# LSTM cell state moved into PSUM, and PE keep-busy matmuls moved into the spare half of the next gate bank, with two fill banks

A Trainium2 kernel in Tile, reviewed for correctness before it was run.

## The reference

~~~python
import numpy as np
import jax
import jax.numpy as jnp
def _softmax(x, axis=-1):
    return jax.nn.softmax(x, axis=axis)
def _gelu(x):
    return jax.nn.gelu(x, approximate=True)
def _silu(x):
    return jax.nn.silu(x)
def _sigmoid(x):
    return jax.nn.sigmoid(x)
def _layernorm(x, axis=-1, eps=1e-05):
    m = jnp.mean(x, axis=axis, keepdims=True)
    v = jnp.var(x, axis=axis, keepdims=True)
    return (x - m) / jnp.sqrt(v + eps)
def _scatter_add(tgt, idx, src, axis=0):
    return tgt.at[idx].add(src)
def _segment_sum(src, seg, n):
    return jax.ops.segment_sum(src, seg, n)
kernel_name = 'mk_cond_resid_d2_seqx_r4_da0455'
def setup_inputs(seed: int=0):
    np.random.seed(seed)
    _w = jnp.asarray
    def _rec_inputs():
        import jax
        import jax.numpy as jnp
        _rk = jax.random.key(seed)
        x = -0.000125 + 0.9999 * jax.random.normal(jax.random.fold_in(_rk, 1), (2, 1024, 256), jnp.float32)
        _lenS = 1024 - jax.random.randint(jax.random.fold_in(_rk, 7), (2,), 0, max(1, 1024 // 4) + 1, jnp.int32)
        _lenS2 = 1024 - jax.random.randint(jax.random.fold_in(_rk, 8), (2,), 0, max(1, 1024 // 4) + 1, jnp.int32)
        cond_1024 = -0.00493535 + 1.00056 * jax.random.normal(jax.random.fold_in(_rk, 11), (2, 256), jnp.float32)
        return (x, cond_1024)
    x, cond_1024 = _rec_inputs()
    def _L0_cond_setup():
        import jax, jax.numpy as jnp
        import numpy as np
        import math
        N, T, D, H = (64, 128, 256, 256)
        key = jax.random.key(seed)
        k1, k2, k3, k4 = jax.random.split(key, 4)
        x = jax.random.normal(k1, (N, T, D), dtype=jnp.float32)
        h0 = jax.random.normal(k2, (N, H), dtype=jnp.float32)
        Wx = jax.random.normal(k3, (D, 4 * H), dtype=jnp.float32) / math.sqrt(D)
        Wh = jax.random.normal(k4, (H, 4 * H), dtype=jnp.float32) / math.sqrt(H)
        b = jnp.zeros((4 * H,), dtype=jnp.float32)
        return {'x': x, 'h0': h0, 'Wx': Wx, 'Wh': Wh, 'b': b}
    _L0_cond_all = _L0_cond_setup()
    _L0_cond_in = {k: v for k, v in _L0_cond_all.items() if k in ('Wx', 'Wh', 'b')}
    del _L0_cond_all
    def _L1_cond_setup():
        import jax, jax.numpy as jnp
        import numpy as np
        D_MODEL = 256
        D_FF = 1024
        N_EXPERTS = 8
        TOP_K = 2
        N_SHARED = 2
        B, T = (4, 512)
        key = jax.random.key(seed)
        ks = jax.random.split(key, 9)
        Hs = D_FF // 2
        Hr = D_FF // 4
        inp = {'x': jax.random.normal(ks[0], (B, T, D_MODEL), dtype=jnp.float32), 't_emb': jax.random.normal(ks[1], (B, D_MODEL), dtype=jnp.float32), 'W_router': 0.01 * jax.random.normal(ks[2], (N_EXPERTS, 2 * D_MODEL), dtype=jnp.float32), 'router_bias': jnp.zeros((N_EXPERTS,), dtype=jnp.float32), 's_w1': 0.02 * jax.random.normal(ks[3], (N_SHARED, Hs, D_MODEL), dtype=jnp.float32), 's_w3': 0.02 * jax.random.normal(ks[4], (N_SHARED, Hs, D_MODEL), dtype=jnp.float32), 's_w2': 0.02 * jax.random.normal(ks[5], (N_SHARED, D_MODEL, Hs), dtype=jnp.float32), 'r_w1': 0.02 * jax.random.normal(ks[6], (N_EXPERTS, Hr, D_MODEL), dtype=jnp.float32), 'r_w2': 0.02 * jax.random.normal(ks[7], (N_EXPERTS, D_MODEL, Hr), dtype=jnp.float32)}
        return inp
    _L1_cond_all = _L1_cond_setup()
    _L1_cond_in = {k: v for k, v in _L1_cond_all.items() if k in ('W_router', 'router_bias', 's_w1', 's_w3', 's_w2', 'r_w1', 'r_w2')}
    del _L1_cond_all
    return {'x': x, 'cond_1024': cond_1024, 'L0_cond_Wx': _L0_cond_in['Wx'], 'L0_cond_Wh': _L0_cond_in['Wh'], 'L0_cond_b': _L0_cond_in['b'], 'L1_cond_W_router': _L1_cond_in['W_router'], 'L1_cond_router_bias': _L1_cond_in['router_bias'], 'L1_cond_s_w1': _L1_cond_in['s_w1'], 'L1_cond_s_w3': _L1_cond_in['s_w3'], 'L1_cond_s_w2': _L1_cond_in['s_w2'], 'L1_cond_r_w1': _L1_cond_in['r_w1'], 'L1_cond_r_w2': _L1_cond_in['r_w2']}
def reference(x, cond_1024, L0_cond_Wx, L0_cond_Wh, L0_cond_b, L1_cond_W_router, L1_cond_router_bias, L1_cond_s_w1, L1_cond_s_w3, L1_cond_s_w2, L1_cond_r_w1, L1_cond_r_w2):
    import jax
    import jax.numpy as jnp
    def _L0_cond_ref(x, h0, Wx, Wh, b):
        import jax, jax.numpy as jnp
        import numpy as np
        import math
        N, T, D, H = (64, 128, 256, 256)
        Hdim = h0.shape[1]
        c0 = jnp.zeros_like(h0)
        xW = jnp.einsum('ntd,dk->tnk', x, Wx) + b
        def step(carry, xw_t):
            prev_h, prev_c = carry
            a = xw_t + prev_h @ Wh
            i = jax.nn.sigmoid(a[:, :Hdim])
            f = jax.nn.sigmoid(a[:, Hdim:2 * Hdim])
            o = jax.nn.sigmoid(a[:, 2 * Hdim:3 * Hdim])
            g = jnp.tanh(a[:, 3 * Hdim:])
            next_c = f * prev_c + i * g
            next_h = o * jnp.tanh(next_c)
            return ((next_h, next_c), next_h)
        _, hs = jax.lax.scan(step, (h0, c0), xW)
        return jnp.transpose(hs, (1, 0, 2))
    def _L1_cond_ref(x, t_emb, W_router, router_bias, s_w1, s_w3, s_w2, r_w1, r_w2):
        import jax, jax.numpy as jnp
        import numpy as np
        D_MODEL = 256
        D_FF = 1024
        N_EXPERTS = 8
        TOP_K = 2
        N_SHARED = 2
        B, T = (4, 512)
        Bn, Tn, C = x.shape
        N = Bn * Tn
        x_flat = x.reshape(N, C)
        t_flat = jnp.broadcast_to(t_emb[:, None, :], (Bn, Tn, C)).reshape(N, C)
        shared_out = jnp.zeros_like(x_flat)
        for e in range(N_SHARED):
            h = jax.nn.silu(x_flat @ s_w1[e].T) * (x_flat @ s_w3[e].T)
            shared_out = shared_out + h @ s_w2[e].T
        shared_out = shared_out / N_SHARED
        router_in = jnp.concatenate([x_flat, t_flat], axis=-1)
        s = jax.nn.sigmoid((router_in @ W_router.T).astype(jnp.float32))
        sel_scores = s + router_bias
        _, topk_idx = jax.lax.top_k(sel_scores, TOP_K)
        s_sel = jnp.take_along_axis(s, topk_idx, axis=1)
        denom = jnp.sum(s_sel, axis=1, keepdims=True)
        gates = jnp.where(denom > 1e-09, s_sel / (denom + 1e-09), 1.0 / TOP_K).astype(x.dtype)
        gates_full = jnp.sum(jax.nn.one_hot(topk_idx, N_EXPERTS, dtype=x.dtype) * gates[..., None], axis=1)
        routed_out = jnp.zeros_like(x_flat)
        for e in range(N_EXPERTS):
            h = jax.nn.gelu(x_flat @ r_w1[e].T, approximate=False)
            routed_out = routed_out + h @ r_w2[e].T * gates_full[:, e:e + 1]
        out = (shared_out + routed_out) / (N_SHARED + TOP_K)
        return out.reshape(Bn, Tn, C)
    x = x + _L0_cond_ref(x, cond_1024, L0_cond_Wx, L0_cond_Wh, L0_cond_b)
    x = x + _L1_cond_ref(x, cond_1024, L1_cond_W_router, L1_cond_router_bias, L1_cond_s_w1, L1_cond_s_w3, L1_cond_s_w2, L1_cond_r_w1, L1_cond_r_w2)
    return x
_drawn_inputs = setup_inputs
def setup_inputs(seed=0):
    import zlib
    import numpy as np
    out = dict(_drawn_inputs(seed))
    spreads = {'L0_cond_b': (0.0, 0.1), 'L1_cond_router_bias': (0.0, 0.737)}
    factors = {'cond_1024': 8.0,
     'L1_cond_W_router': 8.0,
     'L1_cond_s_w1': 8.0,
     'L1_cond_s_w3': 8.0,
     'L1_cond_s_w2': 8.0,
     'L1_cond_r_w1': 5.933,
     'L1_cond_r_w2': 5.759}
    for name, (base, spread) in spreads.items():
        noise = np.random.default_rng([zlib.crc32(name.encode()), seed]).standard_normal(out[name].shape)
        drawn = base * np.exp(spread * noise) if base else spread * noise
        out[name] = jnp.asarray(drawn.astype(out[name].dtype))
    for name, factor in factors.items():
        out[name] = (out[name] * factor).astype(out[name].dtype)
    return out
~~~

## The kernel before

This version passed the check below.

~~~python
from collections import deque
from contextlib import ExitStack
import concourse.bass as bass
import concourse.tile as tile
from concourse import mybir
from concourse.masks import make_identity
from concourse._compat import with_exitstack
F32 = mybir.dt.float32
BF16 = mybir.dt.bfloat16
AF = mybir.ActivationFunctionType
ALU = mybir.AluOpType
AX = mybir.AxisListType
PSUM = bass.MemoryType.PSUM
P = 128
N = 2
T = 1024
D = 256
K = D // P
Q = 4
ROWS = P // Q
TB = ROWS // N
E = 8
HR = 256
NS = 2
HS = 512
TOP_K = 2
GROUPS = [128] * 7 + [64] * 2
FILL_BANKS = 3
ROOM = 4
OUT_SCALE = 1.0 / (NS + TOP_K)
RSQRT2 = 0.7071067811865476
BLOCKS = [(0, 0, 0, 128), (0, 1, 0, 64), (1, 0, 0, 128), (0, 1, 64, 128), (1, 1, 0, 128)]
class Fill:
    def __init__(self):
        self.pe, self.act, self.dve = deque(), deque(), deque()
        self.step = 0
        self.banks = FILL_BANKS
    def add(self, queue, cost, fn, lag):
        queue.append((self.step + lag, cost, fn))
    def to_act(self, cost, fn, lag=0):
        self.add(self.act, cost, fn, lag)
    def to_dve(self, cost, fn, lag=1):
        self.add(self.dve, cost, fn, lag)
    def run(self, queue, budget):
        while queue and queue[0][0] <= self.step and queue[0][1] <= budget:
            _, cost, fn = queue.popleft()
            budget -= cost
            fn()
    def run_pe(self, count):
        done = 0
        while done < count and self.pe and self.pe[0][0] <= self.banks:
            opens, fn = self.pe.popleft()
            self.banks -= opens
            fn()
            done += 1
        return done
    def let_go(self):
        self.banks += 1
@with_exitstack
def lstm_moe_kernel(
    ctx: ExitStack,
    tc: tile.TileContext,
    xT: bass.AP,
    condT: bass.AP,
    wx: bass.AP,
    wh: bass.AP,
    b: bass.AP,
    wrT: bass.AP,
    rbias: bass.AP,
    s_w1T: bass.AP,
    s_w3T: bass.AP,
    s_w2T: bass.AP,
    r_w1T: bass.AP,
    r_w2T: bass.AP,
    out: bass.AP,
):
    nc = tc.nc
    const = ctx.enter_context(tc.tile_pool(name="const", bufs=1))
    wx_sb = const.tile([P, K, 4 * D], F32, name="wx_sb")
    wh_sb = const.tile([P, K, 4 * D], F32, name="wh_sb")
    cond_sb = const.tile([P, K, N], F32, name="cond_sb")
    xT_sb = const.tile([P, K, T, N], F32, name="xT_sb")
    b_sb = const.tile([P, 4 * D], F32, name="b_sb")
    one_sb = const.tile([P, ROWS], F32, name="one_sb")
    nc.vector.memset(b_sb, 0.0)
    nc.vector.memset(one_sb, 0.0)
    nc.vector.memset(one_sb[0:1, :], 1.0)
    xT_v = xT.rearrange("(k p) t n -> p k t n", p=P)
    nc.sync.dma_start(out=b_sb[0:1, :], in_=b)
    nc.sync.dma_start(out=cond_sb, in_=condT.rearrange("(k p) n -> p k n", p=P))
    for k in range(K):
        nc.sync.dma_start(out=wx_sb[:, k, :], in_=wx[k * P : (k + 1) * P, :])
        nc.scalar.dma_start(out=wh_sb[:, k, :], in_=wh[k * P : (k + 1) * P, :])
    for q in range(4):
        for k in range(K):
            cols = slice(q * T // 4, (q + 1) * T // 4)
            nc.sync.dma_start(out=xT_sb[:, k, cols, :], in_=xT_v[:, k, cols, :])
    wr_sb = const.tile([P, 2 * K, E], F32, name="wr_sb")
    rb_sb = const.tile([P, E], F32, name="rb_sb")
    w1_sb = const.tile([P, K, NS * HS], F32, name="w1_sb")
    w3_sb = const.tile([P, K, NS * HS], F32, name="w3_sb")
    w2_sb = const.tile([P, NS * HS // P, D], F32, name="w2_sb")
    r1_sb = const.tile([P, K, E * HR], F32, name="r1_sb")
    r2_sb = const.tile([P, E * HR // P, D], F32, name="r2_sb")
    nc.sync.dma_start(out=wr_sb, in_=wrT.rearrange("(k p) e -> p k e", p=P))
    nc.sync.dma_start(out=rb_sb, in_=rbias.to_broadcast([P, E]))
    nc.sync.dma_start(out=w1_sb, in_=s_w1T.rearrange("(k p) f -> p k f", p=P))
    nc.sync.dma_start(out=w3_sb, in_=s_w3T.rearrange("(k p) f -> p k f", p=P))
    nc.sync.dma_start(out=w2_sb, in_=s_w2T.rearrange("(c p) d -> p c d", p=P))
    nc.sync.dma_start(out=r1_sb, in_=r_w1T.rearrange("(k p) f -> p k f", p=P))
    nc.sync.dma_start(out=r2_sb, in_=r_w2T.rearrange("(c p) d -> p c d", p=P))
    SHARED = OUT_SCALE / NS
    ident = const.tile([P, P], F32, name="ident")
    make_identity(nc, ident)
    ident_s = const.tile([P, P], F32, name="ident_s")
    nc.vector.tensor_scalar(ident_s, ident, 1.0 / SHARED, None, ALU.mult)
    rev = const.tile([P, E], F32, name="rev")
    nc.gpsimd.iota(
        rev,
        pattern=[[-1, E]],
        base=E,
        channel_multiplier=0,
        allow_small_or_imprecise_dtypes=True,
    )
    x2T = const.tile([P, K, T, N], F32, name="x2T")
    gates_ps = ctx.enter_context(tc.tile_pool(name="gates_ps", bufs=2, space=PSUM))
    fill_ps = ctx.enter_context(tc.tile_pool(name="fill_ps", bufs=FILL_BANKS, space=PSUM))
    stepp = ctx.enter_context(tc.tile_pool(name="step", bufs=3))
    stepsp = ctx.enter_context(tc.tile_pool(name="steps", bufs=2))
    hidden = ctx.enter_context(tc.tile_pool(name="hidden", bufs=1))
    work = ctx.enter_context(tc.tile_pool(name="work", bufs=3))
    route = ctx.enter_context(tc.tile_pool(name="route", bufs=2))
    fill = Fill()
    busy_ps = ctx.enter_context(tc.tile_pool(name="busy_ps", bufs=1, space=PSUM))
    busy_w = const.tile([P, P], BF16, name="busy_w")
    busy_x = const.tile([P, 512], BF16, name="busy_x")
    nc.vector.memset(busy_w, 1.0)
    nc.vector.memset(busy_x, 1.0)
    busy = busy_ps.tile([P, 512], F32, name="busy")
    cond_lg = const.tile([P, E], F32, name="cond_lg")
    x2 = x2T.rearrange("p k t n -> p k (t n)")
    out_tn = out.rearrange("n t d -> t n d")
    def condition_scores():
        cond_b = const.tile([P, K, P // N, N], F32, name="cond_b")
        nc.vector.tensor_copy(
            cond_b, cond_sb.unsqueeze(2).to_broadcast([P, K, P // N, N])
        )
        lg = fill_ps.tile([P, 2, 256], F32, name="ps_f")[:, :, :E]
        for k in range(K):
            nc.tensor.matmul(
                lg[:, 0, :], cond_b[:, k].rearrange("p s n -> p (s n)"), wr_sb[:, K + k, :],
                start=(k == 0), stop=(k == K - 1),
            )
        nc.vector.tensor_copy(cond_lg, lg[:, 0, :])
    def experts(t0, S):
        W = N * S
        NT = W // P
        mov = [x2[:, k, N * t0 : N * t0 + W] for k in range(K)]
        st = {}
        def lhs(k, i):
            return toks(mov[k], i)
        def toks(a, i):
            return a[:, i * P : (i + 1) * P]
        def scores(i):
            if i == 0:
                st["lg"] = fill_ps.tile([P, 2, 256], F32, name="ps_f")[:, :, :E]
            for k in range(K):
                nc.tensor.matmul(
                    st["lg"][:, i, :], lhs(k, i), wr_sb[:, k, :],
                    start=(k == 0), stop=(k == K - 1),
                )
            if i == NT - 1:
                fill.to_dve(0.2, add_condition)
        def big(name):
            return route.tile([P, NT, E], F32, name=name)
        def small(name):
            return route.tile([P, NT], F32, name=name)
        def wide(a):
            return a.unsqueeze(2).to_broadcast([P, NT, E])
        def add_condition():
            st["z"] = big("z")
            nc.vector.tensor_add(
                st["z"], st["lg"][:, :NT, :], cond_lg.unsqueeze(1).to_broadcast([P, NT, E])
            )
            fill.let_go()
            fill.to_act(0.25, squash, lag=1)
        def squash():
            st["s"] = big("s")
            nc.scalar.activation(st["s"], st["z"], AF.Sigmoid)
            for fn in choose():
                fill.to_dve(0.18, fn)
        def choose():
            s = st["s"]
            rev_w = rev.unsqueeze(1).to_broadcast([P, NT, E])
            ops = []
            sel0 = big("sel")
            ops.append(lambda: nc.vector.tensor_tensor(
                sel0, s, rb_sb.unsqueeze(1).to_broadcast([P, NT, E]), ALU.add))
            sel = sel0
            hots = []
            for j in range(TOP_K):
                m, eq, pos = small(f"m{j}"), big(f"eq{j}"), big(f"pos{j}")
                first, hot = small(f"first{j}"), big(f"hot{j}")
                ops.append(lambda m=m, sel=sel: nc.vector.tensor_reduce(m, sel, AX.X, ALU.max))
                ops.append(lambda eq=eq, sel=sel, m=m: nc.vector.tensor_tensor(
                    eq, sel, wide(m), ALU.is_equal))
                ops.append(lambda pos=pos, eq=eq: nc.vector.tensor_tensor(pos, eq, rev_w, ALU.mult))
                ops.append(lambda first=first, pos=pos: nc.vector.tensor_reduce(
                    first, pos, AX.X, ALU.max))
                ops.append(lambda hot=hot, pos=pos, first=first: nc.vector.tensor_tensor(
                    hot, pos, wide(first), ALU.is_equal))
                hots.append(hot)
                if j + 1 < TOP_K:
                    left = big(f"left{j}")
                    ops.append(lambda left=left, hot=hot, sel=sel: nc.vector.scalar_tensor_tensor(
                        left, hot, -3.0e38, sel, ALU.mult, ALU.add))
                    sel = left
            hot, picked = big("hot"), big("picked")
            den, ok, den_e, rec = small("den"), small("ok"), small("den_e"), small("rec")
            rec_ok, even = small("rec_ok"), small("even")
            scaled, evened, gate = big("scaled"), big("evened"), big("gate")
            st["gate"] = gate
            g = OUT_SCALE / 2
            ops += [
                lambda: nc.vector.tensor_add(hot, hots[0], hots[1]),
                lambda: nc.vector.tensor_mul(picked, hot, s),
                lambda: nc.vector.tensor_reduce(den, picked, AX.X, ALU.add),
                lambda: nc.vector.tensor_scalar(ok, den, 1e-9, None, ALU.is_gt),
                lambda: nc.vector.tensor_scalar(den_e, den, 1e-9, None, ALU.add),
                lambda: nc.vector.reciprocal(rec, den_e),
                lambda: nc.vector.scalar_tensor_tensor(rec_ok, rec, g, ok, ALU.mult, ALU.mult),
                lambda: nc.vector.tensor_scalar(
                    even, ok, -g / TOP_K, g / TOP_K, ALU.mult, ALU.add),
                lambda: nc.vector.tensor_tensor(scaled, picked, wide(rec_ok), ALU.mult),
                lambda: nc.vector.tensor_tensor(evened, hot, wide(even), ALU.mult),
                lambda: nc.vector.tensor_add(gate, scaled, evened),
            ]
            return ops
        def up_product(ps, half, w, c, k):
            nc.tensor.matmul(
                ps[:, half, :W], w[:, k, c * P : (c + 1) * P], mov[k],
                start=(k == 0), stop=(k == K - 1), skip_group_check=True,
            )
        def shared_up(c, i):
            if i == 0:
                if c == 0:
                    st["h_s"] = hidden.tile([P, NS * HS // P, N * P], F32, name="h_s")
                st["up"] = fill_ps.tile([P, 2, 256], F32, name="ps_f")
            up_product(st["up"], i // K, w3_sb if i // K else w1_sb, c, i % K)
            if i == 2 * K - 1:
                ps = st["up"]
                fill.to_act(0.4, lambda: shared_act(c, ps))
        def shared_act(c, ps):
            sg = work.tile([P, N * P], F32, name="sg")
            nc.scalar.activation(sg[:, :W], ps[:, 0, :W], AF.Sigmoid)
            y = work.tile([P, N * P], F32, name="y")
            fill.to_dve(0.4, lambda: nc.vector.tensor_mul(y[:, :W], ps[:, 0, :W], sg[:, :W]))
            fill.to_dve(0.4, lambda: shared_gate(c, ps, y))
        def shared_gate(c, ps, y):
            nc.vector.tensor_mul(st["h_s"][:, c, :W], ps[:, 1, :W], y[:, :W])
            fill.let_go()
        def routed_up(c2, i):
            if i == 0:
                if c2 == 0:
                    st["h_r"] = hidden.tile([P, E * HR // P, N * P], F32, name="h_r")
                st["up"] = fill_ps.tile([P, 2, 256], F32, name="ps_f")
            up_product(st["up"], i // K, r1_sb, 2 * c2 + i // K, i % K)
            if i == 2 * K - 1:
                ps = st["up"]
                fill.to_act(0.65, lambda: routed_act(c2, ps))
        def routed_act(c2, ps):
            er = work.tile([P, 2, N * P], F32, name="er")
            nc.scalar.activation(er[:, :, :W], ps[:, :, :W], AF.Erf, scale=RSQRT2)
            for half in range(2):
                fill.to_dve(0.45, lambda half=half: routed_gate(c2, half, ps, er))
        def routed_gate(c2, half, ps, er):
            nc.vector.scalar_tensor_tensor(
                st["h_r"][:, 2 * c2 + half, :W], er[:, half, :W], 1.0, ps[:, half, :W],
                ALU.add, ALU.mult,
            )
            if half:
                fill.let_go()
        def shared_down(i, c):
            if c < 0:
                st["down"] = fill_ps.tile([P, 2, 256], F32, name="ps_f")
                x_kqj = st["down"][:, 0, :].rearrange("p (q k j) -> p k q j", q=Q, k=K)
                for k in range(K):
                    nc.tensor.matmul(
                        x_kqj[:, k], lhs(k, i), ident_s,
                        start=(k == 0), stop=False, skip_group_check=True,
                    )
                return
            last = c == NS * HS // P - 1
            nc.tensor.matmul(
                st["down"][:, 0, :], toks(st["h_s"][:, c, :], i), w2_sb[:, c, :],
                start=False, stop=last, skip_group_check=True,
            )
            if last:
                ps = st["down"]
                fill.to_dve(0.45, lambda: begin_sum(i, ps))
        def begin_sum(i, ps):
            st["acc", i] = work.tile([P, D], F32, name="acc")
            nc.vector.tensor_scalar(st["acc", i], ps[:, 0, :], SHARED, None, ALU.mult)
            fill.let_go()
        def routed_down(i, e2, j):
            if j == 0:
                st["down"] = fill_ps.tile([P, 2, 256], F32, name="ps_f")
            ps, half, h = st["down"], j // (HR // P), j % (HR // P)
            c = (2 * e2 + half) * (HR // P) + h
            nc.tensor.matmul(
                ps[:, half, :], toks(st["h_r"][:, c, :], i), r2_sb[:, c, :],
                start=(h == 0), stop=(h == HR // P - 1), skip_group_check=True,
            )
            if j == 2 * (HR // P) - 1:
                for half in range(2):
                    fill.to_dve(0.5, lambda half=half: add_expert(i, 2 * e2 + half, ps[:, half, :]))
        def add_expert(i, e, ps):
            acc = st["acc", i]
            nc.vector.scalar_tensor_tensor(
                acc, ps, st["gate"][:, i, e : e + 1], acc, ALU.mult, ALU.add
            )
            if e % 2:
                fill.let_go()
            if e == E - 1:
                t = t0 + i * (P // N)
                nc.sync.dma_start(out=out_tn[t : t + P // N], in_=acc)
        units = [(int(i == 0), lambda i=i: scores(i)) for i in range(NT)]
        for c in range(NS * HS // P):
            units += [(int(i == 0), lambda c=c, i=i: shared_up(c, i)) for i in range(2 * K)]
        for c2 in range(E * HR // P // 2):
            units += [(int(i == 0), lambda c2=c2, i=i: routed_up(c2, i)) for i in range(2 * K)]
        for i in range(NT):
            units += [
                (int(c < 0), lambda i=i, c=c: shared_down(i, c))
                for c in range(-1, NS * HS // P)
            ]
            for e2 in range(E // 2):
                units += [
                    (int(j == 0), lambda i=i, e2=e2, j=j: routed_down(i, e2, j))
                    for j in range(2 * (HR // P))
                ]
        fill.pe.extend(units)
    SLOT = K * ROWS
    DIAG = SLOT + N
    hs, diags = [], []
    for i in range(2):
        flat = const.tile([P, TB * DIAG], F32, name=f"h{i}")
        nc.gpsimd.memset(flat, 0.0)
        hs.append(flat[:, : TB * SLOT].rearrange("p (u k r) -> p u k r", k=K, r=ROWS))
        diags.append(flat.rearrange("p (u s) -> p u s", s=DIAG)[:, :, :SLOT])
    def h_at(t):
        return hs[t // TB % 2][:, t % TB]
    def h_cols(t):
        u = t % TB
        return h_at(t)[:, :, N * u : N * (u + 1)]
    def project(ps, grp, k):
        for m in range(K):
            for q in range(Q):
                cols = slice(q * D + m * P, q * D + (m + 1) * P)
                nc.tensor.matmul(
                    ps[m][q * ROWS : (q + 1) * ROWS],
                    one_sb if k < 0 else xT_sb[:, k, grp * TB : (grp + 1) * TB, :],
                    b_sb[:, cols] if k < 0 else wx_sb[:, k, cols],
                    start=(k < 0),
                    stop=False,
                    skip_group_check=True,
                )
    def gates_tile():
        tiles = [gates_ps.tile([P, 2, P], F32, name=f"ps{m}") for m in range(K)]
        return [[a[:, i] for a in tiles] for i in range(2)]
    def residual(grp, u0, u1):
        t0 = grp * TB - 1
        nc.gpsimd.tensor_add(
            x2T[:, :, t0 + u0 : t0 + u1, :],
            xT_sb[:, :, t0 + u0 : t0 + u1, :],
            diags[grp % 2][:, u0:u1].rearrange("p u (k r) -> p k u r", r=ROWS)[:, :, :, :N],
        )
    ends, e0 = {}, 0
    for S in GROUPS:
        ends[e0 + S - 1] = (e0, S)
        e0 += S
    assert e0 == T
    nc.vector.tensor_copy(h_cols(0), cond_sb)
    zero = const.tile([P, TB, K, N], F32, name="zero")
    nc.vector.memset(zero, 0.0)
    def results():
        flat = stepsp.tile([P, TB, K, 9 * N], F32, name="results")
        sgm = flat[:, :, :, : 6 * N].rearrange("p u m (a n z) -> p u m a n z", n=N, z=2)
        gf = flat[:, :, :, 6 * N : 8 * N].rearrange("p u m (n z) -> p u m n z", z=2)
        for m in range(K):
            nc.scalar.activation(sgm[:, :, m, 0, :, 0], zero[:, :, m], AF.Copy)
        return sgm, gf, flat[:, :, :, 8 * N :]
    nxt_results = results()
    c_prev = [stepp.tile([P, N, 2], F32, name=f"c{m}") for m in range(K)]
    for m in range(K):
        nc.vector.memset(c_prev[m], 0.0)
    nxt, nxt_turned = gates_tile()
    for k in range(-1, K):
        project(nxt, 0, k)
    condition_scores()
    due = 0
    for t in range(T):
        fill.step = t
        grp, u = divmod(t, TB)
        if u == 0:
            ps, turned = nxt, nxt_turned
            sgm, gf, tnh = nxt_results
        for k, m, c0, c1 in BLOCKS:
            for q in range(Q):
                nc.tensor.matmul(
                    ps[m][q * ROWS : (q + 1) * ROWS][:, c0:c1],
                    h_at(t)[:, k, :],
                    wh_sb[:, k, q * D + m * P + c0 : q * D + m * P + c1],
                    start=False,
                    stop=(u == TB - 1 and k == K - 1),
                    skip_group_check=True,
                )
        ahead = t + TB < T and u in (1, 6, 11)
        if ahead:
            if u == 1:
                nxt, nxt_turned = gates_tile()
            project(nxt, grp + 1, u // 5 - 1)
        left = max(1, due - t)
        done = fill.run_pe(-(-len(fill.pe) // left))
        for _ in range(ROOM - 2 * done - 2 * ahead):
            nc.tensor.matmul(busy, busy_w, busy_x, start=True, stop=True, skip_group_check=True)
        rows = slice(N * u, N * (u + 1))
        gT = [turned[m].rearrange("p (a r) -> p a r", r=ROWS) for m in range(K)]
        c_new = [stepp.tile([P, N, 2], F32, name=f"c{m}") for m in range(K)]
        seen = [stepp.tile([P, N], F32, name=f"seen{m}") for m in range(K)]
        def transpose(m):
            nc.vector.transpose(turned[m], ps[m])
        def squash(m):
            nc.scalar.activation(sgm[:, u, m, :, :, 1], gT[m][:, 0:3, rows], AF.Sigmoid)
            nc.scalar.activation(gf[:, u, m, :, 0], gT[m][:, 3, rows], AF.Tanh)
        def forget(m):
            nc.vector.tensor_mul(gf[:, u, m, :, 1], sgm[:, u, m, 1, :, 1], c_prev[m][:, :, 1])
        def cell(m):
            nc.vector.tensor_copy(seen[m], gf[:, u, m, :, 0])
            nc.vector.tensor_tensor_scan(
                c_new[m].rearrange("p n z -> p (n z)"),
                sgm[:, u, m, 0].rearrange("p n z -> p (n z)"),
                gf[:, u, m].rearrange("p n z -> p (n z)"),
                0.0, ALU.mult, ALU.add,
            )
        def squash_cell(m):
            nc.scalar.activation(tnh[:, u, m], c_new[m][:, :, 1], AF.Tanh)
        def output(m):
            nc.vector.tensor_mul(h_cols(t + 1)[:, m], sgm[:, u, m, 2, :, 1], tnh[:, u, m])
        for fn in (transpose, squash):
            for m in range(K):
                fn(m)
        for m in range(K):
            forget(m)
            cell(m)
            squash_cell(m)
        for m in range(K):
            output(m)
        if u == TB // 2 and t + TB < T:
            nxt_results = results()
        else:
            fill.run(fill.act, 1.0)
        c_prev = c_new
        if u == TB - 1:
            residual(grp, int(grp == 0 or t - TB in ends), TB)
        if t in ends:
            residual(grp + 1, 0, 1)
            if t == T - 1:
                drain(fill)
            t0, S = ends[t]
            experts(t0, S)
            due = t + S
        if u == TB // 2 and t > TB:
            met = stepp.tile([P, 1], F32, name="met")
            nc.vector.tensor_copy(met, x2T[:, 0, t - u - 2, :1])
        fill.run(fill.dve, 0.5)
    drain(fill)
def drain(fill):
    while fill.pe or fill.act or fill.dve:
        fill.step += 1
        fill.run_pe(4)
        fill.run(fill.act, 100.0)
        fill.run(fill.dve, 100.0)
def kernel(
    x,
    cond_1024,
    L0_cond_Wx,
    L0_cond_Wh,
    L0_cond_b,
    L1_cond_W_router,
    L1_cond_router_bias,
    L1_cond_s_w1,
    L1_cond_s_w3,
    L1_cond_s_w2,
    L1_cond_r_w1,
    L1_cond_r_w2,
):
    import numpy as np
    import concourse.bacc as bacc
    from concourse.bass_utils import run_bass_kernel_spmd
    def units(w):
        w = np.asarray(w)
        return w.reshape(Q, K, ROWS, -1).swapaxes(0, 1).reshape(w.shape)
    def gates(w):
        w = np.asarray(w)
        return w.reshape(-1, 4, Q, K, ROWS).transpose(0, 2, 3, 1, 4).reshape(w.shape)
    def up(w):
        return units(np.asarray(w).transpose(2, 0, 1).reshape(D, -1))
    def down(w):
        return np.asarray(w).transpose(0, 2, 1).reshape(-1, D)
    wr = np.asarray(L1_cond_W_router).T
    ins = {
        "xT": units(np.asarray(x).transpose(2, 1, 0)),
        "condT": units(np.asarray(cond_1024).T),
        "wx": gates(units(L0_cond_Wx)),
        "wh": gates(units(L0_cond_Wh)),
        "b": gates(np.asarray(L0_cond_b).reshape(1, -1)),
        "wrT": np.concatenate([units(wr[:D]), units(wr[D:])]),
        "rbias": np.asarray(L1_cond_router_bias).reshape(1, -1),
        "s_w1T": up(L1_cond_s_w1),
        "s_w3T": up(L1_cond_s_w3),
        "s_w2T": down(L1_cond_s_w2),
        "r_w1T": up(L1_cond_r_w1),
        "r_w2T": down(L1_cond_r_w2),
    }
    nc = bacc.Bacc("TRN2", target_bir_lowering=False, num_devices=1)
    arrays, args = {}, []
    for name, a in ins.items():
        a = np.ascontiguousarray(a)
        arrays[f"in_{name}_dram"] = a
        args.append(
            nc.dram_tensor(
                f"in_{name}_dram", a.shape, mybir.dt.from_np(a.dtype), kind="ExternalInput"
            ).ap()
        )
    args.append(nc.dram_tensor("out_dram", (N, T, D), F32, kind="ExternalOutput").ap())
    with tile.TileContext(nc) as tc:
        with tc.manual_schedule():
            lstm_moe_kernel(tc, *args)
    r = run_bass_kernel_spmd(nc, [arrays], core_ids=[0])
    return r.results[0]["out_dram"]
~~~

## The change

The change keeps the LSTM cell state of each half in its own PSUM bank, as two alternating slots, so that ScalarE and VectorE exchange it there instead of through rotating SBUF tiles. To pay for those two banks, the fill pool drops from three banks to two and the keep-warm matmuls lose their private bank. They now add fp32 zeros into the unused last 256 columns of the next group's gate tile, which is taken at the start of each group. The number of filler matmuls per step is reduced to match.

~~~diff
--- before.py
+++ after.py
@@ -24,10 +24,10 @@
 NS = 2
 HS = 512
 TOP_K = 2
 GROUPS = [128] * 7 + [64] * 2
-FILL_BANKS = 3
-ROOM = 4
+FILL_BANKS = 2
+ROOM = 2
 OUT_SCALE = 1.0 / (NS + TOP_K)
 RSQRT2 = 0.7071067811865476
 BLOCKS = [(0, 0, 0, 128), (0, 1, 0, 64), (1, 0, 0, 128), (0, 1, 64, 128), (1, 1, 0, 128)]
 class Fill:
@@ -124,20 +124,17 @@
     )
     x2T = const.tile([P, K, T, N], F32, name="x2T")
     gates_ps = ctx.enter_context(tc.tile_pool(name="gates_ps", bufs=2, space=PSUM))
     fill_ps = ctx.enter_context(tc.tile_pool(name="fill_ps", bufs=FILL_BANKS, space=PSUM))
+    cells_ps = ctx.enter_context(tc.tile_pool(name="cells_ps", bufs=1, space=PSUM))
     stepp = ctx.enter_context(tc.tile_pool(name="step", bufs=3))
     stepsp = ctx.enter_context(tc.tile_pool(name="steps", bufs=2))
     hidden = ctx.enter_context(tc.tile_pool(name="hidden", bufs=1))
     work = ctx.enter_context(tc.tile_pool(name="work", bufs=3))
     route = ctx.enter_context(tc.tile_pool(name="route", bufs=2))
     fill = Fill()
-    busy_ps = ctx.enter_context(tc.tile_pool(name="busy_ps", bufs=1, space=PSUM))
-    busy_w = const.tile([P, P], BF16, name="busy_w")
-    busy_x = const.tile([P, 512], BF16, name="busy_x")
-    nc.vector.memset(busy_w, 1.0)
-    nc.vector.memset(busy_x, 1.0)
-    busy = busy_ps.tile([P, 512], F32, name="busy")
+    busy_x = const.tile([P, 2 * P], F32, name="busy_x")
+    nc.vector.memset(busy_x, 0.0)
     cond_lg = const.tile([P, E], F32, name="cond_lg")
     x2 = x2T.rearrange("p k t n -> p k (t n)")
     out_tn = out.rearrange("n t d -> t n d")
     def condition_scores():
@@ -365,10 +362,10 @@
                     stop=False,
                     skip_group_check=True,
                 )
     def gates_tile():
-        tiles = [gates_ps.tile([P, 2, P], F32, name=f"ps{m}") for m in range(K)]
-        return [[a[:, i] for a in tiles] for i in range(2)]
+        tiles = [gates_ps.tile([P, 4, P], F32, name=f"ps{m}") for m in range(K)]
+        return [a[:, 0] for a in tiles], [a[:, 1] for a in tiles], tiles[0][:, 2:]
     def residual(grp, u0, u1):
         t0 = grp * TB - 1
         nc.gpsimd.tensor_add(
             x2T[:, :, t0 + u0 : t0 + u1, :],
@@ -390,12 +387,13 @@
         for m in range(K):
             nc.scalar.activation(sgm[:, :, m, 0, :, 0], zero[:, :, m], AF.Copy)
         return sgm, gf, flat[:, :, :, 8 * N :]
     nxt_results = results()
-    c_prev = [stepp.tile([P, N, 2], F32, name=f"c{m}") for m in range(K)]
+    cells = [cells_ps.tile([P, 2, N, 2], F32, name=f"c{m}") for m in range(K)]
+    c_prev = [cells[m][:, 1] for m in range(K)]
     for m in range(K):
-        nc.vector.memset(c_prev[m], 0.0)
-    nxt, nxt_turned = gates_tile()
+        nc.vector.memset(cells[m], 0.0)
+    nxt, nxt_turned, _ = gates_tile()
     for k in range(-1, K):
         project(nxt, 0, k)
     condition_scores()
     due = 0
@@ -403,8 +401,9 @@
         fill.step = t
         grp, u = divmod(t, TB)
         if u == 0:
             ps, turned = nxt, nxt_turned
+            nxt, nxt_turned, busy = gates_tile()
             sgm, gf, tnh = nxt_results
         for k, m, c0, c1 in BLOCKS:
             for q in range(Q):
                 nc.tensor.matmul(
@@ -416,18 +415,19 @@
                     skip_group_check=True,
                 )
         ahead = t + TB < T and u in (1, 6, 11)
         if ahead:
-            if u == 1:
-                nxt, nxt_turned = gates_tile()
             project(nxt, grp + 1, u // 5 - 1)
         left = max(1, due - t)
         done = fill.run_pe(-(-len(fill.pe) // left))
-        for _ in range(ROOM - 2 * done - 2 * ahead):
-            nc.tensor.matmul(busy, busy_w, busy_x, start=True, stop=True, skip_group_check=True)
+        for _ in range(ROOM - done - ahead if t else 0):
+            nc.tensor.matmul(
+                busy.rearrange("p a j -> p (a j)"), busy_x[:, :P], busy_x,
+                start=False, stop=False, skip_group_check=True,
+            )
         rows = slice(N * u, N * (u + 1))
         gT = [turned[m].rearrange("p (a r) -> p a r", r=ROWS) for m in range(K)]
-        c_new = [stepp.tile([P, N, 2], F32, name=f"c{m}") for m in range(K)]
+        c_new = [cells[m][:, t % 2] for m in range(K)]
         seen = [stepp.tile([P, N], F32, name=f"seen{m}") for m in range(K)]
         def transpose(m):
             nc.vector.transpose(turned[m], ps[m])
         def squash(m):
~~~

## The check

The check is the build for the chip, then a run in the instruction-level simulator with its race detector on. The run must end, and the outputs must be finite and agree with the reference within bounds. The ways it can end:

A. it passes
B. a data race: two accesses to the same memory (SBUF, PSUM or DRAM) that nothing orders, a PSUM bank conflict among them
C. a semaphore race: a wait that different increments can meet, or an increment or clear that is not ordered with a wait and can change what the wait sees
D. deadlock or hang: instructions wait on each other for ever, whether the build finds the cycle, the simulator stops, or the run times out
E. NaN or inf turns up in an output or on the way
F. wrong values: finite, but they differ from the reference by more than the check allows
G. a read of memory that was never written or still holds another tile's data, or an access out of bounds
H. the build refuses the kernel: no space, an operand or instruction that the hardware rules do not allow, or a check of the builder such as low-precision accumulation
I. the chip stops the program with an error

## The review, before the run

**PSUM space.** `gates_ps` has tags ps0 and ps1 with two buffers each, and `[P, 4, P]` F32 is exactly 2 KiB, so it takes 4 banks. `fill_ps` takes 2, and `cells_ps` takes c0 and c1 with one buffer each. That is 8 of 8, so it fits.

**Cell state.**
- `nc.vector.memset(cells[m], 0.0)` covers both slots.
- Step 0 reads slot 1 (`c_prev = [cells[m][:, 1] ...]`) and writes slot `t % 2` = 0. Each later step reads what the previous step wrote.
- The scan reads two SBUF operands and writes fp32 PSUM. `forget` has a single PSUM input, and ScalarE reads column z=1. All are legal.
- Bank c0: ScalarE's `squash_cell(0)` at t follows the scan through data. VectorE's next touch is `forget(0)` at t+1, which needs `squash(0)` of t+1, later in ScalarE's queue. Bank c1 behaves the same way.
- A slot is rewritten two steps later, after both of its readers.

**Gate tile taken at u == 0.** The slot being reused belonged to the previous group. Its last readers are the transpose and the sigmoid/tanh of the step before. Both are emitted earlier, and both precede the h that this step's recurrent matmuls need. The release wait points backward, so there is no cycle. The extra tile pair taken at t=1008 has no later `project`, and its ps1 is never written, so it needs no slot.

**Filler against gates in one bank.** The filler writes columns 256–511 of nxt ps0, the gates use 0–127 and the transposes 128–255. `start=False` leaves the gate columns' written-bits alone. `project(..., -1)` at u=1 is the only `start=True` per quadrant of the bank. VectorE and ScalarE do not touch this bank until it becomes `ps`, and by then the fillers have moved to the other slot. No bank conflict.

**Filler before the start flag: the place that deserves least trust.**
- t=0 is excluded by `if t else 0`. At t=1, project opens the bank first, and the filler then overwrites on clear bits.
- At t=16, two fillers run (`fill.pe` is empty, `ahead` is false) in the first slot before its new start. Columns 256–511 there were never written, but the set-up project cleared the bits of that bank in all four quadrants. The filler therefore overwrites with 0.
- At t=32 the other slot's bits are still set by fillers of t=1..15, so zero is added to bytes an earlier tile wrote. Those bytes are zeros and no engine reads the columns. The sum stays finite and harmless.
- The remaining risk is that the simulator counts this accumulation as a read of an earlier tile's bytes. `shared_down` already accumulates with `start=False` into columns its new tile has not written, but there the bits are clear. That precedent is only partial.

**Two fill banks.** `run_pe` refuses to open a bank when none is left. Each opened bank is returned by a VectorE item whose chain does not need another bank.
- Fewer banks only delay PE relative to ScalarE and VectorE emission, so `h_s`, `h_r` and `gate` are still written before they are read.
- Banks are returned in opening order. The one place where order could flip is the last `routed_up` against `shared_down`. That would need nine `shared_down` units to pass before one ScalarE item. At 1 to 4 units a step they take at least three steps.
- The final stretch carries about 140 units over 64 steps. It is limited by VectorE, and `drain` finishes what is left.
- At most two `sg`/`y`/`er` tiles are in flight against three buffers.

**Operands.** `busy_x` is fully memset. The lhsT is [128,128], the rhs [128,256] and the output [128,256], inside one bank. fp32 at this width is already used by `up_product`. A negative count in `range(ROOM - done - ahead ...)` yields no iterations.

**Numerics.** The cell state is still fp32 with the same operations, so results should not change.

Chances: A 66%, B 4%, C 1%, D 4%, E 4%, F 3%, G 14%, H 3%, I 1%.

Forecast: A.

## The result

The version read memory that it had not written, or went out of bounds.

~~~text
RuntimeError: Attempt to read data for psum tensor ps0_1514 (id: 10) accessed memory that's potentially conflicting with
  - ps0_180 (line 366, id: 6)
~~~

## The repair

A later version passed the same check. Against the failing version:

~~~diff
--- before.py
+++ after.py
@@ -419,10 +419,10 @@
             project(nxt, grp + 1, u // 5 - 1)
         left = max(1, due - t)
         done = fill.run_pe(-(-len(fill.pe) // left))
-        for _ in range(ROOM - done - ahead if t else 0):
+        for _ in range(ROOM - done - ahead):
             nc.tensor.matmul(
                 busy.rearrange("p a j -> p (a j)"), busy_x[:, :P], busy_x,
-                start=False, stop=False, skip_group_check=True,
+                start=(u == 0), stop=False, skip_group_check=True,
             )
         rows = slice(N * u, N * (u + 1))
         gT = [turned[m].rearrange("p (a r) -> p a r", r=ROWS) for m in range(K)]
~~~

## Why

**The lines.** The fault is made by three parts of the code together. The gate tile is now taken at the start of a group, `nxt, nxt_turned, busy = gates_tile()` under `if u == 0`. Its first matmul with a start flag, `project(nxt, grp + 1, u // 5 - 1)`, runs only at u == 1. Between the two, the fillers of u == 0 write the new tile's columns 256–511 with `start=False`. The guard `if t else 0` removes this only at t = 0.

**Order of events.** Tag ps0 has two slots. Call the ps0 tiles A (set-up), B (taken at t = 0), C (t = 16) and D (t = 32). A and C share one slot, B and D the other.

- t = 1: `project` with k = -1 clears the written-bits of B's bank. The filler then overwrites columns 256–511 and sets their bits. The fillers up to t = 15 add to B's own bytes.
- t = 16: the fillers open C. The set-up project cleared that bank, and columns 256–511 were never written, so their bits are clear. The filler overwrites and nothing old is read.
- t = 16 to 31: B is `ps`. Its matmuls all have `start=False`, and VectorE transposes do not change bits. The bits of B's columns 256–511 stay set.
- t = 32: `fill.pe` is still empty and `ahead` is false, so two fillers run. The first is D's first write. With `start=False` on set bits it accumulates, so it reads bytes that B wrote.

**The tool's names.** Line 366 is the `tiles = [...]` line of `gates_tile`.

Counting PSUM tiles from 1 gives c0, c1, A's pair 3 and 4, `ps_f` 5, B's ps0 6, C's ps0 8 and D's ps0 10. The message names ids 6 and 10.

The suffixes agree if tiles and instructions share one counter. Between B's ps0 and D's ps0 there are:

- 32 × 38 recurrent matmuls, VectorE and ScalarE step operations and `seen` tiles, which is 1216;
- 56 fillers;
- 48 projection matmuls;
- 3 gate tiles;
- 6 names from `results()`;
- 2 residual adds;
- 2 names for `met`.

That is 1333, and 180 + 1333 + 1 = 1514.

**The repair.** `start=(u == 0)` removes the fault. A filler at u == 0 now clears the bits of the bank and overwrites, so it never reads the earlier tile. Nothing is lost by that clearing, because the projection into this tile has not begun. At u == 1 the projection clears the bank again, so the next filler overwrites, and later ones add to the tile's own bytes. This is a cure, since the read of old bytes is gone in every group that has a projection.

Dropping `if t else 0` does not remove the fault. It gives t = 0 its fillers back, which the start flag makes legal.

**Not settled.** In the last group there is no `project`. A filler after u == 0 there avoids the old bytes if a filler ran at u == 0 or if the earlier tile left the bits clear. The passing run raised no objection, but the code states no such guarantee.

## On a chip

By the code and the Trainium skill's PSUM page, this instance would do no harm: a matmul without the start flag adds where the bit is set, the old bytes are zeros from earlier fillers, the addend is zero, and no engine reads columns 256–511. Here only the checker objects. The same order with non-zero old bytes in columns that an engine reads would add stale data and raise no error.

## The review in hindsight

The review found the exact event: "At t=32 the other slot's bits are still set by fillers of t=1..15, so zero is added to bytes an earlier tile wrote." It then named case G as the remaining risk, gave it 14%, and forecast A.

The two sentences after it, which end "The sum stays finite and harmless.", are true of the values. What went wrong is the weight given to them: harmless values were allowed to outweigh the access itself, although the check also fails a read of another tile's bytes. An accumulation on bits that an earlier tile set, onto bytes that the new tile has not written, is such a read, whatever the values are.

The supporting precedent did not carry over, and the review itself called it "only partial". In `shared_down` the k = 0 matmul has `start=(k == 0)` and clears the bits before the later `start=False` matmuls reach new columns. The filler at u == 0 has no such opener in its own tile, because `project` comes a step later. The removed filler line had `start=True`, and the guard `if t else 0` covers only the first trip. Those lines showed the gap from the tile taken at t = 32 onward.

## What to carry to other kernels

When a matmul with no start flag is moved into a rotating PSUM tile, find the first matmul that touches each quadrant of each bank of each new tile and check that it carries the start flag or finds the written-bits clear. Follow the written-bits of each slot through several turns, until the pattern repeats: an early use of a slot can find clear bits and pass, while a later one finds them set by the previous tile. An accumulation onto set bits is a read of what lies there, even when both the addend and the old bytes are zero.
